# A change to a kernel

A Trainium2 kernel in Tile for eight cores. Each change is traced through the code before it is run; then its result is given, and at the end why.

## The inputs

From the reference program:

~~~python
kernel_name = 'mk_xattn_ffn_d1_seqx_r4_e438a9'
~~~

The reference program's inputs, by name, type and shape, before any split over the cores:

~~~text
x: bfloat16 [8, 512, 256]
ctx_1024: bfloat16 [8, 512, 256]
L0_xattn_Wq: bfloat16 [256, 256]
L0_xattn_bq: bfloat16 [256]
L0_xattn_Wk: bfloat16 [256, 256]
L0_xattn_bk: bfloat16 [256]
L0_xattn_Wv: bfloat16 [256, 256]
L0_xattn_bv: bfloat16 [256]
L0_xattn_gamma: bfloat16 [256]
L0_xattn_beta: bfloat16 [256]
L0_ffn_gate_w: bfloat16 [8, 256]
L0_ffn_expert_w: bfloat16 [8, 256, 256]
~~~

## The kernel

This version passes the check below.

~~~python
from concourse import bass, mybir
BF = mybir.dt.bfloat16
F32 = mybir.dt.float32
I32 = mybir.dt.int32
U32 = mybir.dt.uint32
ALU = mybir.AluOpType
AF = mybir.ActivationFunctionType
ET = mybir.EngineType
def input_shard_spec():
    sp = (("core_a", "core_b", "hbm"), None, None)
    return {"x": sp, "ctx_1024": sp}
def kernel(tc, ins, outs):
    nc = tc.nc
    with (
        tc.sbuf_pool(name="const", bufs=1) as cp,
        tc.sbuf_pool(name="work", bufs=2) as wp,
        tc.sbuf_pool(name="ptile", bufs=8) as pp,
        tc.psum_pool(name="psum", bufs=1) as sp,
        tc.manual_schedule(),
    ):
        _body(tc, nc, ins, outs[0], cp, wp, pp, sp)
def _body(tc, nc, ins, out, cp, wp, pp, sp):
    x, ctx = ins["x"], ins["ctx_1024"]
    x_sb = cp.tile([128, 4, 256], BF, name="x_sb")
    ctxT = cp.tile([128, 2, 512], BF, name="ctxT")
    wk = cp.tile([128, 2, 256], BF, name="wk")
    wq = cp.tile([128, 2, 256], BF, name="wq")
    wvT = cp.tile([128, 2, 256], BF, name="wvT")
    weT = cp.tile([128, 2, 2048], BF, name="weT")
    rows = cp.tile([1, 2, 16, 2, 16], BF, name="rows")
    bvb = cp.tile([128, 256], BF, name="bvb")
    wkD = cp.tile([128, 2, 16, 2, 16], BF, name="wkD")
    wqD = cp.tile([128, 2, 16, 2, 16], BF, name="wqD")
    gb = cp.tile([128, 2, 256], BF, name="gb")
    gw = cp.tile([8, 256], BF, name="gw")
    xr = x[0].rearrange("(c p) f -> p c f", p=128)
    nc.sync.dma_start(out=x_sb[:, 0, :], in_=xr[:, 0, :])
    nc.scalar.dma_start(out=wk[:], in_=ins["L0_xattn_Wk"][:, :].rearrange("(b p) i -> p b i", p=128))
    nc.sync.dma_start_transpose(out=ctxT[:], in_=ctx[0])
    nc.scalar.dma_start(out=wq[:], in_=ins["L0_xattn_Wq"][:, :].rearrange("(b p) i -> p b i", p=128))
    nc.scalar.dma_start(out=x_sb[:, 1, :], in_=xr[:, 1, :])
    nc.sync.dma_start_transpose(out=wvT[:], in_=ins["L0_xattn_Wv"][:, :])
    nc.sync.dma_start_transpose(out=weT[:], in_=ins["L0_ffn_expert_w"][:, :, :].rearrange("e f h -> (e f) h"))
    one1 = cp.tile([128, 128], BF, name="one1")
    onesm = cp.tile([128, 512], BF, name="onesm")
    ident = cp.tile([128, 128], BF, name="ident")
    negI = cp.tile([128, 128], BF, name="negI")
    iota8 = cp.tile([128, 8], F32, name="iota8")
    iotai = cp.tile([128, 8], I32, name="iotai")
    V = cp.tile([128, 4, 16, 32], BF, name="V")
    xb = cp.tile([128, 4, 256], BF, name="xb")
    st1 = cp.tile([128, 4, 6], F32, name="st1")
    mv1 = cp.tile([128, 4, 2], F32, name="mv1")
    rs1 = cp.tile([128, 4], F32, name="rs1")
    xn = cp.tile([128, 4, 256], BF, name="xn")
    KT = cp.tile([128, 4, 512], BF, name="KT")
    QT = cp.tile([128, 4, 512], BF, name="QT")
    xnT = cp.tile([128, 2, 512], BF, name="xnT")
    biasc = cp.tile([128, 8], F32, name="biasc")
    gT = cp.tile([128, 2, 8], BF, name="gT")
    warm = cp.tile([1, 1], F32, name="warm")
    mhalf = cp.tile([128, 4], F32, name="mhalf")
    chk = cp.tile([128, 4], F32, name="chk")
    okc = cp.tile([128, 4], F32, name="okc")
    o3 = cp.tile([128, 258], BF, name="o3")
    everys = [cp.tile([128, 8, 258 if c == 3 else 256], BF, name="ev%d" % c) for c in range(4)]
    ev3 = everys[3]
    okm = cp.tile([128, 1], BF, name="okm")
    flag = cp.tile([1, 1], I32, name="flag")
    nc.vector.memset(one1[:], 1.0)
    nc.vector.memset(onesm[:], 1.0)
    nc.vector.memset(mhalf[:], -0.5)
    nc.scalar.activation(out=warm[:], in_=one1[0:1, 0:1], func=AF.Exp)
    nc.gpsimd.dma_start(out=rows[:, 0], in_=ins["L0_xattn_bk"][:].rearrange("(h d) -> h d", d=16).unsqueeze(1).to_broadcast([16, 2, 16]).unsqueeze(0))
    nc.gpsimd.dma_start(out=rows[:, 1], in_=ins["L0_xattn_bq"][:].rearrange("(h d) -> h d", d=16).unsqueeze(1).to_broadcast([16, 2, 16]).unsqueeze(0))
    nc.gpsimd.affine_select(out=ident[:], in_=one1[:], compare_op=ALU.is_equal, fill=0.0, base=0, pattern=[[-1, 128]], channel_multiplier=1)
    nc.gpsimd.dma_start(out=x_sb[:, 2:4, :], in_=xr[:, 2:4, :])
    nc.gpsimd.dma_start(out=bvb[:], in_=ins["L0_xattn_bv"][:].unsqueeze(0).to_broadcast([128, 256]))
    nc.vector.memset(V[:].rearrange("p a b c -> p (a b c)").bitcast(U32), 0)
    def rstd(dst, var):
        nc.vector.tensor_scalar_add(dst, var, 1e-5)
        nc.gpsimd.tensor_tensor(out=dst, in0=dst, in1=mhalf[:, 0 : dst.shape[1]], op=ALU.pow)
    def ln1a(cs):
        for c in cs:
            nc.vector.bn_stats(st1[:, c, :], x_sb[:, c, :])
        for c in cs:
            nc.vector.bn_aggr(mv1[:, c, :], st1[:, c, :])
        lo, hi = cs[0], cs[-1] + 1
        rstd(rs1[:, lo:hi], mv1[:, lo:hi, 1])
    def ln1b(c):
        nc.vector.tensor_scalar(out=xn[:, c, :], in0=x_sb[:, c, :], scalar1=mv1[:, c, 0:1], scalar2=rs1[:, c : c + 1], op0=ALU.subtract, op1=ALU.mult)
    def wdup(ps, dst, src, h0, h1, eng):
        n = (h1 - h0) * 32
        b0 = h0 // 8
        for kb in range(2):
            nc.tensor.matmul(
                ps[:, kb * n : (kb + 1) * n],
                lhsT=src[:, b0, kb * 128 : (kb + 1) * 128],
                rhs=ident[:, 16 * (h0 - 8 * b0) : 16 * (h1 - 8 * b0)].rearrange("p (h d) -> p h d", d=16).unsqueeze(2).to_broadcast([128, h1 - h0, 2, 16]),
                start=True, stop=True, skip_group_check=True,
            )
        if eng is None:
            return
        sv = ps[:, 0 : 2 * n].rearrange("p (k m) -> p k m", k=2)
        dv = dst[:, :, h0:h1].rearrange("p k h j d -> p k (h j d)")
        if eng == "act":
            nc.scalar.activation(out=dv, in_=sv, func=AF.Copy)
        else:
            nc.vector.tensor_copy(dv, sv)
    def bank(i, shape=(128, 512), dt=F32):
        return sp.tile(list(shape), dt, name="b%d" % i, offset=2048 * i)
    def wdev(ps, dst, c):
        nc.vector.tensor_copy(dst[:, :, 4 * c : 4 * c + 4].rearrange("p k h j d -> p k (h j d)"), ps[:, 0:256].rearrange("p (k m) -> p k m", k=2))
    def dup(ap, c):
        return ap[:, 4 * c : 4 * c + 4].rearrange("p h j d -> p (h j d)")
    def dummy(k, n=512, ps=None):
        ps = ps or bank(6)
        for _ in range(k):
            nc.tensor.matmul(ps[:, 0:n], lhsT=onesm[:, 0:128], rhs=onesm[:, 0:n], start=True, stop=True, skip_group_check=True)
    zero1 = cp.tile([128, 128], BF, name="zero1")
    nc.gpsimd.memset(zero1[:], 0.0)
    def dummyz(c, h, k):
        for _ in range(k):
            nc.tensor.matmul(accs[c][:, 256 * h : 256 * h + 256], lhsT=zero1[:], rhs=onesm[:, 0:256], start=False, stop=False, skip_group_check=True)
    def biases(bps):
        for i in range(2):
            for c in range(4):
                j = 4 * i + c
                nc.tensor.matmul(bps[:, j : j + 1], lhsT=dup(rows[:, i], c), rhs=onesm[0:1, 0:1], start=True, stop=True, skip_group_check=True)
        nc.vector.tensor_copy(biasc[:], bps[:, 0:8])
    def xtr(b, cs):
        n = len(cs) * 128
        ps = bank(b, [128, 2, 256], BF)
        for i, c in enumerate(cs):
            for kb in range(2):
                nc.tensor.transpose(ps[:, kb, i * 128 : (i + 1) * 128], xn[:, c, kb * 128 : (kb + 1) * 128], ident[:])
        nc.vector.tensor_copy(xnT[:, :, cs[0] * 128 : (cs[-1] + 1) * 128], ps[:, :, 0:n])
    pairs = [(0, (0, 1, 2, 3), qq) for qq in range(4)]
    pairs += [(c, (2 * kp, 2 * kp + 1), qh) for c in range(1, 4) for qh in range(2) for kp in range(2)]
    NP = len(pairs)
    def qk(t, S, hls):
        c, kcs, qq = t
        w = 512 // len(kcs)
        for kk, kc in enumerate(kcs):
            for hl in hls:
                o = (hl % 2) * 512 + kk * w
                dst = S[hl // 2][:, o : o + w]
                src = QT[32 * hl : 32 * hl + 32, c, :]
                if c:
                    dst = dst.rearrange("p (q r) -> p q r", r=32)
                    src = src.rearrange("p (r q) -> p q r", q=16)[:, 8 * qq : 8 * qq + 8, :]
                else:
                    src = src[:, qq * 128 : (qq + 1) * 128]
                nc.tensor.matmul(dst, lhsT=KT[32 * hl : 32 * hl + 32, c, kc * 128 : (kc + 1) * 128], rhs=src, start=True, stop=True, skip_group_check=True, tile_position=(32 * hl, 0))
    ring = [0]
    def stile(j=None):
        if j is None:
            j = ring[0] = (ring[0] + 1) % 3
        return sp.tile([128, 1024], F32, name="S%d" % j, offset=4096 * j)
    def ex(S):
        P = pp.tile([128, 1024], BF, name="P")
        nc.scalar.activation(out=P[:], in_=S[:], func=AF.Exp, scale=0.5, bias=-24.0)
        return P
    def pv(acc, P, t):
        c, kcs, qq = t
        w = 512 // len(kcs)
        for kk, kc in enumerate(kcs):
            for hl in range(4):
                o = (hl % 2) * 512 + kk * w
                nc.tensor.matmul(acc[32 * hl : 32 * hl + 32, qq * w : (qq + 1) * w], lhsT=V[:, kc, 4 * c + hl, :], rhs=P[hl // 2][:, o : o + w], start=kc == 0, stop=kc == 3, tile_position=(0, 32 * hl), skip_group_check=True)
    def state(c):
        d = dict(
            zt=wp.tile([128, 16, 32], F32, name="zt%d" % c),
            rec=wp.tile([128, 16], F32, name="rec%d" % c),
            y=wp.tile([128, 256], BF, name="y%d" % c),
            s1=wp.tile([128, 12], F32, name="s1%d" % c),
            m1=wp.tile([128, 2], F32, name="m1%d" % c),
            r1=wp.tile([128, 1], F32, name="r1%d" % c),
            t=wp.tile([128, 256], F32, name="t%d" % c),
            x2=wp.tile([128, 256], BF, name="x2%d" % c),
            s2=wp.tile([128, 6], F32, name="s2%d" % c),
            m2=wp.tile([128, 2], F32, name="m2%d" % c),
            r2=wp.tile([128, 1], F32, name="r2%d" % c),
            sc=wp.tile([128, 8], F32, name="sc%d" % c),
            mx=wp.tile([128, 8], F32, name="mx%d" % c),
            ix=wp.tile([128, 8], U32, name="ix%d" % c),
            oh=wp.tile([128, 8], F32 if c >= 2 else BF, name="oh%d" % c),
            xT=wp.tile([128, 2, 128], BF, name="xT%d" % c),
            o=wp.tile([128, 256], BF, name="o%d" % c),
            sm=wp.tile([128, 1], BF, name="sm%d" % c),
            nt=wp.tile([128, 256], BF, name="nt%d" % c),
            h=wp.tile([128, 256], BF, name="h%d" % c),
            xs=wp.tile([128, 256], F32, name="xs%d" % c),
            gj=wp.tile([128, 16], F32, name="gj%d" % c),
        )
        return d
    def z1(c, d, acc, h):
        zt, rec = d["zt"], d["rec"]
        q = slice(8 * h, 8 * h + 8)
        if c == 0:
            if h == 0:
                nc.vector.transpose(zt[:], acc[:].rearrange("p (r q) -> p q r", q=16))
        else:
            nc.vector.transpose(zt[:, q, :], acc[:, 256 * h : 256 * h + 256].rearrange("p (q r) -> p q r", r=32))
        nc.vector.reciprocal(rec[:, q], zt[:, q, 16])
    def z2(c, d, h, eng):
        zt, rec, y = d["zt"], d["rec"], d["y"]
        q = slice(8 * h, 8 * h + 8)
        f = slice(128 * h, 128 * h + 128)
        eng.tensor_tensor(out=zt[:, q, 0:16], in0=zt[:, q, 0:16], in1=rec[:, q].unsqueeze(2).to_broadcast([128, 8, 16]), op=ALU.mult)
        eng.tensor_tensor(out=y[:, f].rearrange("p (q d) -> p q d", d=16), in0=zt[:, q, 0:16], in1=xn[:, c, f].rearrange("p (q d) -> p q d", d=16), op=ALU.add)
    def z3(d, h):
        nc.vector.bn_stats(d["s1"][:, 6 * h : 6 * h + 6], d["y"][:, 128 * h : 128 * h + 128])
    def stat1(d):
        nc.vector.bn_aggr(d["m1"][:], d["s1"][:])
        rstd(d["r1"][:], d["m1"][:, 1:2])
    def guard(c, d):
        nc.vector.scalar_tensor_tensor(out=d["gj"][:], in0=d["zt"][:, :, 16], scalar=d["m1"][:, 1:2], in1=d["rec"][:], op0=ALU.add, op1=ALU.add, accum_out=chk[:, c : c + 1])
    def x2_pool(c, d):
        nc.vector.tensor_scalar(out=d["nt"][:], in0=d["y"][:], scalar1=d["m1"][:, 0:1], scalar2=d["r1"][:], op0=ALU.subtract, op1=ALU.mult)
        nc.gpsimd.tensor_tensor(out=d["t"][:], in0=d["nt"][:], in1=gb[:, 0, :], op=ALU.mult)
        nc.gpsimd.tensor_tensor(out=d["x2"][:], in0=d["t"][:], in1=xb[:, c, :], op=ALU.add)
    def x2_t(d):
        nc.vector.scalar_tensor_tensor(out=d["t"][:], in0=d["y"][:], scalar=d["m1"][:, 0:1], in1=gb[:, 0, :], op0=ALU.subtract, op1=ALU.mult)
    def x2_dve(c, d, acc_sum):
        with nc.allow_low_precision(reason="row sum feeds a bf16 matmul operand"):
            nc.vector.scalar_tensor_tensor(out=d["x2"][:], in0=d["t"][:], scalar=d["r1"][:], in1=xb[:, c, :], op0=ALU.mult, op1=ALU.add, accum_out=d["sm"][:] if acc_sum else None)
    def stat2a(d):
        nc.vector.bn_stats(d["s2"][:], d["x2"][:])
    def stat2b(d):
        nc.vector.bn_aggr(d["m2"][:], d["s2"][:])
    def stat2c(d):
        rstd(d["r2"][:], d["m2"][:, 1:2])
    def stat2(d):
        nc.vector.bn_stats(d["s2"][:], d["x2"][:])
        nc.vector.bn_aggr(d["m2"][:], d["s2"][:])
        rstd(d["r2"][:], d["m2"][:, 1:2])
    def hnorm(d, xs=True):
        nc.vector.tensor_scalar(out=d["h"][:], in0=d["x2"][:], scalar1=d["m2"][:, 0:1], scalar2=d["r2"][:], op0=ALU.subtract, op1=ALU.mult)
        if xs:
            nc.gpsimd.tensor_tensor(out=d["xs"][:], in0=d["x2"][:], in1=d["h"][:], op=ALU.add)
    def htr(d, b=7, ev=True):
        tp = bank(b, [128, 2, 128], BF)
        for kb in range(2):
            nc.tensor.transpose(tp[:, kb, :], d["h"][:, kb * 128 : (kb + 1) * 128], ident[:])
        d["tp"] = tp
        if ev:
            nc.vector.tensor_copy(d["xT"][:], tp[:])
    def gate(d, gps):
        gate_mm(d, gps)
        gate_dve(d, gps)
    def gate_mm(d, gps):
        for kb in range(2):
            nc.tensor.matmul(gps, lhsT=d["xT"][:, kb, :], rhs=gT[:, kb, :], start=kb == 0, stop=kb == 1, skip_group_check=True)
    def gate_dve(d, gps):
        nc.vector.tensor_copy(d["sc"][:], gps)
        nc.vector.max(d["mx"][:], d["sc"][:])
        nc.vector.max_index(d["ix"][:], d["mx"][:], d["sc"][:])
        nc.vector.tensor_scalar(out=d["oh"][:], in0=iota8[:], scalar1=d["ix"][:, 0:1], scalar2=None, op0=ALU.is_equal)
    def ohb_mm(d, es, b=7):
        if 0 in es:
            d["ohb"] = bank(b, [128, 8, 128], BF)
            d["xm"] = wp.tile([128, 2, 8, 128], BF, name="xm")
        for e in es:
            nc.tensor.transpose(d["ohb"][:, e, :], d["oh"][:, e : e + 1].to_broadcast([128, 128]), ident[:])
    def ohb_tt(d, n, kbs=(0, 1)):
        for kb in kbs:
            nc.vector.tensor_tensor(
                out=d["xm"][:, kb, 4 * n : 4 * n + 4, :],
                in0=d["ohb"][:, 4 * n : 4 * n + 4, :],
                in1=d["xT"][:, kb, :].unsqueeze(1).to_broadcast([128, 4, 128]),
                op=ALU.mult,
            )
    def residual(d, sel):
        nc.tensor.matmul(sel, lhsT=ident[:], rhs=d["x2"][:], start=True, stop=False, skip_group_check=True)
        nc.tensor.matmul(sel, lhsT=ident[:], rhs=d["h"][:], start=False, stop=False, skip_group_check=True)
    def experts_m(d, es, b=7, res=False):
        if 0 in es:
            d["sel"] = bank(b)[:, 0:256]
            if res:
                residual(d, d["sel"])
        for e in es:
            for kb in range(2):
                nc.tensor.matmul(d["sel"], lhsT=d["xm"][:, kb, e, :], rhs=weT[:, kb, e * 256 : (e + 1) * 256], start=e == 0 and kb == 0 and not res, stop=e == 7 and kb == 1, skip_group_check=True)
    def out_h(d):
        nc.vector.tensor_tensor(out=d["o"][:], in0=d["sel"], in1=d["xs"][:], op=ALU.add)
    def exp_mm(d, n, e_):
        for kb in range(2):
            nc.tensor.matmul(e_, lhsT=d["xT"][:, kb, :], rhs=weT[:, kb, n * 512 : (n + 1) * 512], start=kb == 0, stop=kb == 1, skip_group_check=True)
    def exp_sel(d, n, e_, eng):
        tmp = d["tmp%d" % n] = wp.tile([128, 2, 256], BF, name="tmp%d" % n)
        if eng == "act":
            for i in range(2):
                e = 2 * n + i
                nc.scalar.activation(out=tmp[:, i, :], in_=e_[:, i * 256 : (i + 1) * 256], func=AF.Copy, scale=d["oh"][:, e : e + 1])
        else:
            nc.vector.tensor_tensor(out=tmp[:], in0=e_.rearrange("p (e f) -> p e f", e=2), in1=d["oh"][:, 2 * n : 2 * n + 2].unsqueeze(2).to_broadcast([128, 2, 256]), op=ALU.mult)
    def exp_acc(d, n, sel, start, stop):
        for i in range(2):
            nc.tensor.matmul(sel, lhsT=ident[:], rhs=d["tmp%d" % n][:, i, :], start=start and i == 0, stop=stop and i == 1, skip_group_check=True)
    def send(c, o, eng):
        ev = everys[c]
        cc.remote_dma_broadcast_einops(ev[:], o[:], remote_sem=cc.sems[c], repeat="R p f -> S p R f")
        cc.wait_inc(cc.sems[c], 16, acquire=[ev[:]])
        eng.dma_start(out=out[:, c * 128 : (c + 1) * 128, :].rearrange("r p f -> p r f"), in_=ev[:, :, 0:256])
    def wd(ps, dst, src, c, eng="dve"):
        wdup(ps, dst, src, 4 * c, 4 * c + 4, eng)
    def mbank():
        return bank(7)
    def kmm(i, c, ps, o=0, n=512):
        w, src = ((wkD, ctxT), (wqD, xnT))[i]
        for kb in range(2):
            nc.tensor.matmul(ps[:, 0:n], lhsT=dup(w[:, kb], c), rhs=src[:, kb, o : o + n], start=kb == 0, stop=kb == 1, skip_group_check=True)
    def kev(i, c, ps, o=0, n=512, eng="dve"):
        dst = (KT, QT)[i][:, c, o : o + n]
        bias = biasc[:, 4 * i + c : 4 * i + c + 1]
        if eng == "act":
            nc.scalar.activation(out=dst, in_=ps[:, 0:n], func=AF.Identity, bias=bias, scale=1.0)
        else:
            nc.vector.tensor_scalar(out=dst, in0=ps[:, 0:n], scalar1=bias, scalar2=None, op0=ALU.add)
    def vmm(kc, ps):
        for kb in range(2):
            nc.tensor.matmul(ps, lhsT=ctxT[:, kb, kc * 128 : (kc + 1) * 128], rhs=wvT[:, kb, :], start=kb == 0, stop=kb == 1, skip_group_check=True)
    def vev(kc, ps):
        nc.vector.tensor_tensor(out=V[:, kc, :, 0:16], in0=ps.rearrange("p (h d) -> p h d", h=16), in1=bvb[:].rearrange("p (h d) -> p h d", h=16), op=ALU.add)
    dummy(4)
    ln1a([0])
    wps = bank(4)
    wd(wps, wkD, wk, 0, "act")
    dummy(2)
    ln1b(0)
    biases(bank(7))
    nc.vector.bn_stats(st1[:, 1, :], x_sb[:, 1, :])
    xtr(3, [0])
    wps = bank(5)
    wd(wps, wqD, wq, 0, "act")
    b0, b1, b2 = bank(0), bank(1), bank(2)
    kmm(0, 0, b0, 0, 256)
    kev(0, 0, b0, 0, 256, "act")
    nc.vector.bn_stats(st1[:, 2, :], x_sb[:, 2, :])
    nc.vector.bn_aggr(mv1[:, 1, :], st1[:, 1, :])
    rstd(rs1[:, 1:2], mv1[:, 1:2, 1])
    kmm(0, 0, b1, 256, 256)
    kmm(1, 0, b2, 0, 128)
    kev(1, 0, b2, 0, 128)
    kev(0, 0, b1, 256, 256, "act")
    ln1b(1)
    S = [stile(0), stile(1)]
    qk(pairs[0], S, (0, 1))
    qk(pairs[0], S, (2, 3))
    nc.gpsimd.dma_start(out=gb[:, 0, :], in_=ins["L0_xattn_gamma"][:].unsqueeze(0).to_broadcast([128, 256]))
    nc.vector.bn_stats(st1[:, 3, :], x_sb[:, 3, :])
    for c in (2, 3):
        nc.vector.bn_aggr(mv1[:, c, :], st1[:, c, :])
    xtr(4, [1])
    rstd(rs1[:, 2:4], mv1[:, 2:4, 1])
    b5 = bank(5)
    dummy(2, 512, b5)
    kmm(1, 0, b5, 128, 128)
    kev(1, 0, b5, 128, 128)
    nc.gpsimd.dma_start(out=gb[:, 1, :], in_=ins["L0_xattn_beta"][:].unsqueeze(0).to_broadcast([128, 256]))
    dummy(2, 512)
    ln1b(2)
    ln1b(3)
    nc.gpsimd.dma_start(out=gw[:], in_=ins["L0_ffn_gate_w"][:, :])
    nc.gpsimd.iota(iotai[:], [[1, 8]], base=0, channel_multiplier=0)
    cctx = tc.collective(replica_groups=[list(range(8))], shared_outs=[e[:] for e in everys], sems=4)
    cc = cctx.__enter__()
    T = {}
    D = {}
    accs = {}
    Ps = {}
    def do_pv(k):
        c = pairs[k][0]
        if c not in accs:
            accs[c] = bank(6)
        pv(accs[c], Ps[k], pairs[k])
    def slot(n):
        if n == 0:
            T["wk"] = bank(7)
            wd(T["wk"], wkD, wk, 1, None)
            T["wq"] = bank(4)
            wd(T["wq"], wqD, wq, 1, None)
            dummy(3, 512, bank(5))
        elif n == 1:
            xtr(6, [2, 3])
            wdev(T["wk"], wkD, 1)
            T["m"] = bank(5)
            kmm(1, 0, T["m"], 256, 256)
            kev(1, 0, T["m"], 256, 256)
        elif n == 2:
            wdev(T["wq"], wqD, 1)
            T["k"] = bank(6)
            kmm(0, 1, T["k"])
        elif n == 3:
            kev(0, 1, T["k"])
            T["q"] = bank(7)
            kmm(1, 1, T["q"])
            wd(bank(5), wkD, wk, 2)
        elif n == 4:
            kev(1, 1, T["q"])
            T["v0"] = bank(4)
            vmm(0, T["v0"][:, 0:256])
            vmm(1, T["v0"][:, 256:512])
            wd(bank(6), wqD, wq, 2)
        elif n == 5:
            vev(0, T["v0"][:, 0:256])
            vev(1, T["v0"][:, 256:512])
            T["v1"] = bank(7)
            vmm(2, T["v1"][:, 0:256])
            vmm(3, T["v1"][:, 256:512])
            wd(bank(6), wkD, wk, 3)
            nc.vector.memset(V[:, :, :, 16:17], 1.0)
        elif n == 6:
            vev(2, T["v1"][:, 0:256])
            vev(3, T["v1"][:, 256:512])
            for c in range(4):
                nc.gpsimd.tensor_tensor(out=xb[:, c, :], in0=x_sb[:, c, :], in1=gb[:, 1, :], op=ALU.add)
        elif n == 7:
            do_pv(0)
            T["m"] = bank(7)
            wd(T["m"], wqD, wq, 3, None)
            gps = T["m"][:, 256:272]
            for b in range(2):
                nc.tensor.matmul(gps[:, b * 8 : b * 8 + 8], lhsT=gw[:, b * 128 : (b + 1) * 128], rhs=ident[0:8, 0:8], start=True, stop=True, skip_group_check=True)
            wdev(T["m"], wqD, 3)
            nc.vector.tensor_copy(gT[:], gps.rearrange("p (b e) -> p b e", b=2))
            nc.vector.tensor_copy(iota8[:], iotai[:])
            nc.vector.tensor_scalar(out=negI[:], in0=ident[:], scalar1=-1.0 / 256.0, scalar2=None, op0=ALU.mult)
        elif n == 8:
            do_pv(1)
            do_pv(2)
            T["m"] = bank(7)
            kmm(0, 2, T["m"])
            kev(0, 2, T["m"])
        elif n == 9:
            do_pv(3)
        elif n == 10:
            d = D[0] = state(0)
            z1(0, d, accs[0], 0)
            z1(0, d, accs[0], 1)
            T["m"] = bank(7)
            kmm(1, 2, T["m"])
            kev(1, 2, T["m"])
            z2(0, d, 0, nc.gpsimd)
            z2(0, d, 1, nc.gpsimd)
        elif n == 11:
            do_pv(4)
        elif n == 12:
            do_pv(5)
            T["m"] = bank(7)
            kmm(0, 3, T["m"])
            kev(0, 3, T["m"])
            z3(D[0], 0)
            z3(D[0], 1)
            stat1(D[0])
            x2_t(D[0])
        elif n == 13:
            D[1] = state(1)
            z1(1, D[1], accs[1], 0)
            x2_dve(0, D[0], False)
            z2(1, D[1], 0, nc.gpsimd)
        elif n == 14:
            T["m"] = bank(7)
            kmm(1, 3, T["m"])
            do_pv(6)
        elif n == 15:
            dummyz(1, 1, 3)
            stat2(D[0])
            kev(1, 3, T["m"])
        elif n == 16:
            do_pv(7)
            hnorm(D[0])
            z1(1, D[1], accs[1], 1)
            z2(1, D[1], 1, nc.vector)
        elif n == 17:
            z3(D[1], 0)
            z3(D[1], 1)
            stat1(D[1])
            dummy(1, 512, bank(7))
        elif n == 18:
            do_pv(8)
            htr(D[0])
            x2_t(D[1])
            dummyz(2, 0, 1)
        elif n == 20:
            do_pv(9)
            T["g"] = bank(7)[:, 0:8]
            gate_mm(D[0], T["g"])
            x2_dve(1, D[1], False)
            gate_dve(D[0], T["g"])
            D[2] = state(2)
            z1(2, D[2], accs[2], 0)
            z2(2, D[2], 0, nc.gpsimd)
            stat2a(D[1])
        elif n == 21:
            stat2b(D[1])
            guard(0, D[0])
            stat2c(D[1])
        elif n == 22:
            ohb_mm(D[0], range(8))
            do_pv(10)
            ohb_tt(D[0], 0)
            ohb_tt(D[0], 1)
        elif n == 23:
            guard(1, D[1])
            dummyz(2, 1, 1)
            z3(D[2], 0)
        elif n == 24:
            do_pv(11)
            experts_m(D[0], (0, 1))
            hnorm(D[1], False)
        elif n == 25:
            experts_m(D[0], (2, 3))
            z1(2, D[2], accs[2], 1)
            z2(2, D[2], 1, nc.vector)
        elif n == 26:
            do_pv(12)
            experts_m(D[0], (4, 5))
            z3(D[2], 1)
            stat1(D[2])
        elif n == 27:
            experts_m(D[0], (6, 7))
            x2_t(D[2])
        elif n == 28:
            do_pv(13)
            D[3] = state(3)
            z1(3, D[3], accs[3], 0)
            out_h(D[0])
            htr(D[1])
            x2_dve(2, D[2], False)
            send(0, D[0]["o"], nc.sync)
            z2(3, D[3], 0, nc.gpsimd)
        elif n == 29:
            stat2a(D[2])
        elif n == 30:
            do_pv(14)
            gate(D[1], bank(7)[:, 0:8])
            ohb_mm(D[1], range(8), 4)
            z3(D[3], 0)
            ohb_tt(D[1], 0)
            ohb_tt(D[1], 1)
    eb = {}
    for k in range(NP):
        nS = None
        early_ = k < 3
        P0 = ex(S[0])
        if k + 1 < NP:
            if early_:
                nS = [stile(0), stile(1)]
            else:
                if k == 3:
                    ring[0] = 1
                nS = [stile(), stile()]
            qk(pairs[k + 1], nS, (0, 1) if early_ else (0, 1, 2, 3))
        slot(2 * k)
        P1 = ex(S[1])
        if early_:
            qk(pairs[k + 1], nS, (2, 3))
        Ps[k] = (P0, P1)
        S = nS
        slot(2 * k + 1)
    d1, d2, d3 = D[1], D[2], D[3]
    V_, A_ = nc.vector, nc.scalar
    do_pv(15)
    zt3, rec3 = d3["zt"], d3["rec"]
    V_.transpose(zt3[:, 8:16, :], accs[3][:, 256:512].rearrange("p (q r) -> p q r", r=32))
    stat2b(d2)
    stat2c(d2)
    V_.reciprocal(rec3[:, 8:16], zt3[:, 8:16, 16])
    guard(2, d2)
    z2(3, d3, 1, V_)
    hnorm(d2, False)
    z3(d3, 1)
    experts_m(d1, (0, 1, 2, 3), 5, True)
    htr(d2, 7, False)
    A_.activation(out=d2["xT"][:], in_=d2["tp"][:], func=AF.Copy)
    experts_m(d1, (4, 5, 6, 7), 5, True)
    g2 = bank(7)[:, 0:8]
    gate_mm(d2, g2)
    A_.activation(out=d1["o"][:], in_=d1["sel"], func=AF.Copy)
    V_.bn_aggr(d3["m1"][:], d3["s1"][:])
    rstd(d3["r1"][:], d3["m1"][:, 1:2])
    send(1, d1["o"], nc.sync)
    x2_t(d3)
    x2_dve(3, d3, True)
    gate_dve(d2, g2)
    eb[2] = [bank(0), bank(1), bank(2), bank(3)]
    exp_mm(d2, 0, eb[2][0][:])
    exp_mm(d2, 1, eb[2][1][:])
    m = bank(6)
    for kb in range(2):
        sl = m[:, kb * 128 : (kb + 1) * 128]
        nc.tensor.matmul(sl, lhsT=d3["x2"][:, kb * 128 : (kb + 1) * 128], rhs=ident[:], start=True, stop=False, skip_group_check=True)
        nc.tensor.matmul(sl, lhsT=d3["sm"][:].to_broadcast([128, 128]), rhs=negI[:], start=False, stop=True, skip_group_check=True)
    A_.activation(out=d3["xT"][:], in_=m[:, 0:256].rearrange("p (k q) -> p k q", k=2), func=AF.Copy)
    exp_mm(d2, 2, eb[2][2][:])
    g3 = bank(7)[:, 0:8]
    gate_mm(d3, g3)
    exp_mm(d2, 3, eb[2][3][:])
    for n in range(3):
        exp_sel(d2, n, eb[2][n][:], "act")
    guard(3, d3)
    V_.tensor_copy(d3["sc"][:], g3)
    V_.tensor_scalar(out=okc[:], in0=chk[:], scalar1=1e30, scalar2=None, op0=ALU.is_le)
    V_.max(d3["mx"][:], d3["sc"][:])
    with nc.allow_low_precision(reason="0 or 1"):
        V_.tensor_reduce(out=o3[:, 256:258], in_=okc[:].unsqueeze(1).to_broadcast([128, 2, 4]), axis=mybir.AxisListType.X, op=ALU.min)
    V_.max_index(d3["ix"][:], d3["mx"][:], d3["sc"][:])
    V_.tensor_scalar(out=d3["oh"][:], in0=iota8[:], scalar1=d3["ix"][:, 0:1], scalar2=None, op0=ALU.is_equal)
    sel2 = bank(4)[:, 0:256]
    d2["sel"] = sel2
    eb[3] = [bank(5), bank(6), bank(7), bank(0)]
    residual(d2, sel2)
    exp_mm(d3, 0, eb[3][0][:])
    exp_mm(d3, 1, eb[3][1][:])
    exp_mm(d3, 2, eb[3][2][:])
    exp_acc(d2, 0, sel2, False, False)
    exp_mm(d3, 3, eb[3][3][:])
    exp_acc(d2, 1, sel2, False, False)
    sel = bank(1)[:, 0:256]
    nc.tensor.matmul(sel, lhsT=ident[:], rhs=d3["x2"][:], start=True, stop=False, skip_group_check=True)
    exp_acc(d2, 2, sel2, False, False)
    exp_sel(d3, 0, eb[3][0][:], "dve")
    stat2a(d3)
    exp_sel(d3, 1, eb[3][1][:], "dve")
    stat2b(d3)
    stat2c(d3)
    exp_sel(d3, 2, eb[3][2][:], "dve")
    exp_sel(d3, 3, eb[3][3][:], "act")
    exp_sel(d2, 3, eb[2][3][:], "act")
    for n in (0, 1, 3, 2):
        exp_acc(d3, n, sel, False, n == 2)
    exp_acc(d2, 3, sel2, False, True)
    mr = wp.tile([128, 1], F32, name="mr")
    xq = wp.tile([128, 256], BF, name="xq")
    nc.vector.tensor_tensor(out=mr[:], in0=d3["m2"][:, 0:1], in1=d3["r2"][:], op=ALU.mult)
    nc.vector.tensor_scalar(out=xq[:], in0=d3["x2"][:], scalar1=mr[:], scalar2=None, op0=ALU.subtract)
    nc.vector.scalar_tensor_tensor(out=o3[:, 0:256], in0=sel, scalar=d3["r2"][:], in1=xq[:], op0=ALU.mult, op1=ALU.add)
    send(3, o3, nc.sync)
    A_.activation(out=d2["o"][:], in_=sel2, func=AF.Copy)
    send(2, d2["o"], nc.scalar)
    cctx.__exit__(None, None, None)
    with nc.allow_low_precision(reason="0 or 1"):
        nc.vector.tensor_reduce(out=okm[:], in_=ev3[:, :, 256], axis=mybir.AxisListType.X, op=ALU.min)
    fps = bank(7)[0:1, 0:1]
    nc.tensor.matmul(fps, lhsT=okm[:], rhs=onesm[:, 0:1], start=True, stop=True, skip_group_check=True)
    nc.vector.tensor_scalar(out=flag[:], in0=fps, scalar1=127.5, scalar2=None, op0=ALU.is_lt)
    fv = nc.values_load(flag[:], min_val=0, max_val=1)
    QTf = QT[:].rearrange("p c q -> p (c q)")
    KTf = KT[:].rearrange("p c q -> p (c q)")
    xnf = xn[:].rearrange("p c f -> p (c f)")
    xbf = xb[:].rearrange("p c f -> p (c f)")
    def exact_chunk(c, V2, oall):
        Qc = wp.tile([128, 512], BF, name="e_q")
        Kc = wp.tile([128, 512], BF, name="e_k")
        Vc = wp.tile([128, 4, 128], BF, name="e_v")
        nc.gpsimd.tensor_copy(Qc[:], QTf[:, bass.ds(c * 512, 512)])
        nc.gpsimd.tensor_copy(Kc[:], KTf[:, bass.ds(c * 512, 512)])
        nc.gpsimd.tensor_copy(Vc[:], V2[:].rearrange("p k h d -> p k (h d)")[:, :, bass.ds(c * 128, 128)])
        acc = bank(6)
        for hl in range(4):
            g = slice(32 * hl, 32 * hl + 32)
            for qt in range(4):
                S = bank(qt % 2)
                nc.tensor.matmul(S[:], lhsT=Qc[g, qt * 128 : (qt + 1) * 128], rhs=Kc[g, :], start=True, stop=True, skip_group_check=True, tile_position=(32 * hl, 0))
                s_ok = wp.tile([128, 512], F32, name="e_ok")
                okn = wp.tile([128, 512], I32, name="e_okn")
                mxr = wp.tile([128, 1], F32, name="e_mx")
                P = wp.tile([128, 512], BF, name="e_p")
                PT = wp.tile([128, 4, 128], BF, name="e_pt")
                nc.gpsimd.memset(s_ok[:], float("-inf"))
                s_sb = wp.tile([128, 512], F32, name="e_s")
                nc.scalar.activation(out=s_sb[:], in_=S[:], func=AF.Copy)
                nc.vector.tensor_tensor(out=okn[:], in0=s_sb[:], in1=s_sb[:], op=ALU.is_equal)
                nc.vector.copy_predicated(s_ok[:], okn[:], s_sb[:])
                nc.vector.tensor_reduce(out=mxr[:], in_=s_ok[:], axis=mybir.AxisListType.X, op=ALU.max)
                nc.gpsimd.tensor_scalar(out=mxr[:], in0=mxr[:], scalar1=-0.5, scalar2=None, op0=ALU.mult)
                nc.scalar.activation(out=P[:], in_=s_ok[:], func=AF.Exp, bias=mxr[:], scale=0.5)
                tp = bank(2 + qt % 2, [128, 4, 128], BF)
                for kc in range(4):
                    nc.tensor.transpose(tp[:, kc, :], P[:, kc * 128 : (kc + 1) * 128], ident[:])
                nc.vector.tensor_copy(PT[:], tp[:])
                for kc in range(4):
                    nc.tensor.matmul(acc[g, qt * 128 : (qt + 1) * 128], lhsT=Vc[:, kc, g], rhs=PT[:, kc, :], start=kc == 0, stop=kc == 3, tile_position=(0, 32 * hl), skip_group_check=True)
        d = state(3)
        zt, rec, y = d["zt"], d["rec"], d["y"]
        za = wp.tile([128, 16, 16], F32, name="e_za")
        zb = wp.tile([128, 16, 16], F32, name="e_zb")
        zok = wp.tile([128, 16, 16], I32, name="e_zok")
        nc.vector.transpose(zt[:], acc[:].rearrange("p (r q) -> p q r", q=16))
        nc.vector.reciprocal(rec[:], zt[:, :, 16])
        nc.vector.tensor_tensor(out=za[:], in0=zt[:, :, 0:16], in1=rec[:].unsqueeze(2).to_broadcast([128, 16, 16]), op=ALU.mult)
        nc.vector.tensor_tensor(out=zok[:], in0=za[:], in1=za[:], op=ALU.is_equal)
        nc.gpsimd.memset(zb[:], 0.0)
        nc.vector.copy_predicated(zb[:], zok[:], za[:])
        nc.vector.tensor_tensor(out=y[:], in0=zb[:].rearrange("p q d -> p (q d)"), in1=xnf[:, bass.ds(c * 256, 256)], op=ALU.add)
        z3(d, 0)
        z3(d, 1)
        stat1(d)
        x2_t(d)
        nc.vector.scalar_tensor_tensor(out=d["x2"][:], in0=d["t"][:], scalar=d["r1"][:], in1=xbf[:, bass.ds(c * 256, 256)], op0=ALU.mult, op1=ALU.add)
        stat2(d)
        hnorm(d)
        htr(d)
        gate(d, bank(7)[:, 0:8])
        d["oh"] = wp.tile([128, 8], BF, name="e_oh")
        nc.vector.tensor_scalar(out=d["oh"][:], in0=iota8[:], scalar1=d["ix"][:, 0:1], scalar2=None, op0=ALU.is_equal)
        ohb_mm(d, range(8))
        ohb_tt(d, 0)
        ohb_tt(d, 1)
        experts_m(d, range(8))
        nc.vector.tensor_tensor(out=oall[:, bass.ds(c * 256, 256)], in0=d["sel"], in1=d["xs"][:], op=ALU.add)
    with tc.If(fv != 0, preferred_fallthrough_block=False):
        V2 = cp.tile([128, 4, 16, 32], BF, name="V2")
        vok = cp.tile([128, 4, 16, 32], mybir.dt.int16, name="vok")
        oall = cp.tile([128, 1024], BF, name="oall")
        eall = cp.tile([128, 8, 1024], BF, name="eall")
        nc.vector.tensor_tensor(out=vok[:], in0=V[:], in1=V[:], op=ALU.is_equal)
        nc.vector.memset(V2[:].rearrange("p a b c -> p (a b c)").bitcast(U32), 0)
        nc.vector.copy_predicated(V2[:], vok[:], V[:])
        with tc.For_i(0, 4, 1) as c:
            exact_chunk(c, V2, oall)
        with tc.collective(replica_groups=[list(range(8))], shared_outs=[eall[:]], sems=1) as cc:
            (recv,) = cc.sems
            cc.remote_dma_broadcast_einops(eall[:], oall[:], remote_sem=recv, repeat="R p f -> S p R f")
            cc.wait_inc(recv, 16, acquire=[eall[:]])
        for c in range(4):
            nc.sync.dma_start(out=out[:, c * 128 : (c + 1) * 128, :].rearrange("r p f -> p r f"), in_=eall[:, :, c * 256 : (c + 1) * 256])
~~~

## The check

Each version is built for the chip and then run in the instruction-level simulator with its race detector on. The run must end, and the outputs must be finite and agree with the reference within bounds. A version can fail by a data race, a semaphore race, a deadlock, NaN or inf, wrong values, a read of memory that it has not written, or a refusal by the build. The simulator fills memory that was never written with NaN and refuses most reads of bytes that still belong to an earlier tile. Tile gives a tile its slot at its first write; tiles of one tag take their slots in the order in which the code first writes them, while other ready work may be reordered; a deadlock over slots is found when the kernel is built.

## Change 1, to the kernel above

~~~diff
--- before.py
+++ after.py
@@ -184,7 +184,7 @@
             sc=wp.tile([128, 8], F32, name="sc%d" % c),
             mx=wp.tile([128, 8], F32, name="mx%d" % c),
             ix=wp.tile([128, 8], U32, name="ix%d" % c),
-            oh=wp.tile([128, 8], F32 if c >= 2 else BF, name="oh%d" % c),
+            oh=wp.tile([128, 8], F32 if c >= 1 else BF, name="oh%d" % c),
             xT=wp.tile([128, 2, 128], BF, name="xT%d" % c),
             o=wp.tile([128, 256], BF, name="o%d" % c),
             sm=wp.tile([128, 1], BF, name="sm%d" % c),
@@ -465,7 +465,7 @@
             kmm(1, 3, T["m"])
             do_pv(6)
         elif n == 15:
-            dummyz(1, 1, 3)
+            dummyz(1, 1, 2)
             stat2(D[0])
             kev(1, 3, T["m"])
         elif n == 16:
@@ -524,22 +524,21 @@
             x2_t(D[2])
         elif n == 28:
             do_pv(13)
+            out_h(D[0])
+            htr(D[1])
             D[3] = state(3)
             z1(3, D[3], accs[3], 0)
-            out_h(D[0])
-            htr(D[1])
+            z2(3, D[3], 0, nc.gpsimd)
             x2_dve(2, D[2], False)
+            gate(D[1], bank(7)[:, 0:8])
             send(0, D[0]["o"], nc.sync)
-            z2(3, D[3], 0, nc.gpsimd)
-        elif n == 29:
-            stat2a(D[2])
         elif n == 30:
             do_pv(14)
-            gate(D[1], bank(7)[:, 0:8])
-            ohb_mm(D[1], range(8), 4)
+            eb[1] = [bank(4), bank(5), bank(0), bank(1)]
+            exp_mm(D[1], 0, eb[1][0][:])
+            exp_mm(D[1], 1, eb[1][1][:])
+            stat2a(D[2])
             z3(D[3], 0)
-            ohb_tt(D[1], 0)
-            ohb_tt(D[1], 1)
     eb = {}
     for k in range(NP):
         nS = None
@@ -572,22 +571,29 @@
     z2(3, d3, 1, V_)
     hnorm(d2, False)
     z3(d3, 1)
-    experts_m(d1, (0, 1, 2, 3), 5, True)
-    htr(d2, 7, False)
-    A_.activation(out=d2["xT"][:], in_=d2["tp"][:], func=AF.Copy)
-    experts_m(d1, (4, 5, 6, 7), 5, True)
+    for n in range(4):
+        exp_sel(d1, n, eb[1][n][:], "act")
+    exp_mm(d1, 2, eb[1][2][:])
+    exp_mm(d1, 3, eb[1][3][:])
+    sel1 = d1["sel"] = bank(2)[:, 0:256]
+    residual(d1, sel1)
+    exp_acc(d1, 0, sel1, False, False)
+    htr(d2, 7, True)
+    exp_acc(d1, 1, sel1, False, False)
     g2 = bank(7)[:, 0:8]
     gate_mm(d2, g2)
-    A_.activation(out=d1["o"][:], in_=d1["sel"], func=AF.Copy)
+    eb[2] = [bank(3), bank(4), bank(5), bank(0)]
+    exp_mm(d2, 0, eb[2][0][:])
+    exp_acc(d1, 2, sel1, False, False)
+    exp_acc(d1, 3, sel1, False, True)
+    exp_mm(d2, 1, eb[2][1][:])
+    A_.activation(out=d1["o"][:], in_=sel1, func=AF.Copy)
     V_.bn_aggr(d3["m1"][:], d3["s1"][:])
     rstd(d3["r1"][:], d3["m1"][:, 1:2])
     send(1, d1["o"], nc.sync)
     x2_t(d3)
     x2_dve(3, d3, True)
     gate_dve(d2, g2)
-    eb[2] = [bank(0), bank(1), bank(2), bank(3)]
-    exp_mm(d2, 0, eb[2][0][:])
-    exp_mm(d2, 1, eb[2][1][:])
     m = bank(6)
     for kb in range(2):
         sl = m[:, kb * 128 : (kb + 1) * 128]
@@ -608,9 +614,9 @@
         V_.tensor_reduce(out=o3[:, 256:258], in_=okc[:].unsqueeze(1).to_broadcast([128, 2, 4]), axis=mybir.AxisListType.X, op=ALU.min)
     V_.max_index(d3["ix"][:], d3["mx"][:], d3["sc"][:])
     V_.tensor_scalar(out=d3["oh"][:], in0=iota8[:], scalar1=d3["ix"][:, 0:1], scalar2=None, op0=ALU.is_equal)
-    sel2 = bank(4)[:, 0:256]
+    sel2 = bank(1)[:, 0:256]
     d2["sel"] = sel2
-    eb[3] = [bank(5), bank(6), bank(7), bank(0)]
+    eb[3] = [bank(2), bank(6), bank(7), bank(3)]
     residual(d2, sel2)
     exp_mm(d3, 0, eb[3][0][:])
     exp_mm(d3, 1, eb[3][1][:])
@@ -618,7 +624,7 @@
     exp_acc(d2, 0, sel2, False, False)
     exp_mm(d3, 3, eb[3][3][:])
     exp_acc(d2, 1, sel2, False, False)
-    sel = bank(1)[:, 0:256]
+    sel = bank(4)[:, 0:256]
     nc.tensor.matmul(sel, lhsT=ident[:], rhs=d3["x2"][:], start=True, stop=False, skip_group_check=True)
     exp_acc(d2, 2, sel2, False, False)
     exp_sel(d3, 0, eb[3][0][:], "dve")
~~~

### Trace

1. Hunks in order.
 - `state`: `oh1` goes from BF16 to F32, in pool `wp`.
 - Slot 15: `dummyz(1, 1, 3)` becomes 2, touching PSUM bank 6.
 - Slots 28 to 30: `out_h`/`htr` move ahead of `state(3)`/`z1`; `gate(D[1])` moves to slot 28 on bank 7; `stat2a(D[2])` moves to slot 30; `ohb_mm`/`ohb_tt` for D[1] go; `eb[1]` takes banks 4, 5, 0, 1, with `exp_mm` for n = 0 and 1.
 - After the loop: `experts_m(d1)` is replaced by `exp_sel`, `exp_mm` 2 and 3, `residual` and `exp_acc` into `sel1` on bank 2; `htr(d2)` evacuates on the vector engine; `eb[2]` moves to banks 3, 4, 5, 0, and its first two `exp_mm` come earlier.
 - Tail: `sel2` moves to bank 1, `eb[3]` to banks 2, 6, 7, 3, and `sel` to bank 4.

2. `oh1` dtype. `exp_sel(..., "act")` passes `scale=d["oh"][:, e : e + 1]`, a per-partition pointer operand in SBUF, now F32 for c = 1. The writer is `gate_dve`, whose `tensor_scalar` with `is_equal` writes 1.0 or 0.0. Does anything still transpose `oh1` against the BF16 `ident`? `ohb_mm(D[1], ...)` was the only such use and is removed; the exact path builds its own BF16 `e_oh`. This closes.

3. `dummyz(1, 1, 2)`. Each matmul adds `zero1` times ones with `start=False`, so one fewer adds one zero fewer. No value changes.

4. Slot 28. `do_pv(13)` completes pair 13, which is c = 3, qh = 0, kp = 1, so half 0 of `accs[3]` is complete before `z1(3, D[3], accs[3], 0)`. `out_h(D[0])` reads D[0]'s `sel` in bank 7, and only then does `htr(D[1])` take a new bank 7 tile. `htr` copies to `xT`, and `gate(D[1], bank(7)[:, 0:8])` reads that copy. The bank 7 tiles run sel, tp, scores, each read before its successor is written. `h` of D[1] was written in slot 24. Closes.

5. Score ring at the end. At k = 3, `ring[0] = 1` gives pair 4 the tiles (S2, S0); pair 5 takes (S1, S2), pair 6 (S0, S1), and so on with period three. Pair 13 is (S2, S0), pair 14 (S1, S2), pair 15 (S0, S1). At k = 15, `P0 = ex(S[0])` reads S0 (banks 0 and 1), then slot 30 runs, then `P1 = ex(S[1])` reads S1 (banks 2 and 3).
 In slot 30, `exp_mm(D[1], 0, ...)` and `exp_mm(D[1], 1, ...)` write banks 4 and 5, which were S2, last read by the second `ex` at k = 14. `xT` of D[1] exists from slot 28. Is `eb` bound when slot 30 runs? `eb = {}` precedes the loop that calls `slot`, so the closure finds it. Closes.
 `bank(0)` and `bank(1)` are only named in slot 30; nothing there writes `eb[1][2]` or `eb[1][3]`.

6. First lines after the loop that use `eb[1]`:
 `for n in range(4): exp_sel(d1, n, eb[1][n][:], "act")`, followed by `exp_mm(d1, 2, eb[1][2][:])` and `exp_mm(d1, 3, eb[1][3][:])`.
 By hand: n = 0 reads bank 4, written in slot 30. n = 1 reads bank 5, written in slot 30. n = 2 emits two activations with `in_=e_[:, i * 256 : (i + 1) * 256]` on `eb[1][2]`, the new bank 0 tile. Who has written that tile? The calls for D[1] are n = 0 and 1 in slot 30, and n = 2 and 3 below this loop. None precedes the read. For n = 3, the bank 1 tile is in the same position.

7. Could dependency tracking put the matmul first? Tile tracks read-after-write from the order in which the code issues accesses, and the body is under `tc.manual_schedule()`. The matmul traced later therefore becomes a write after the read, so any ordering edge it gets runs from the activation to the matmul. No earlier write of these tile objects exists for the activation to wait on. A tile receives its slot at its first write, so at this read `eb[1][2]` holds no slot of its own; the bytes at offset 0 are pair 15's S0 scores, under the other tile `S0`. This is a read of a tile never written, over another tile's data. It does not depend on timing.

8. Could the old bytes at offset 0 be harmless? They are scores of pair 15, not expert products, so even an unchecked read would put wrong data in `tmp2` and `tmp3`, which `exp_acc(d1, 2, ...)` and `exp_acc(d1, 3, ...)` add into `sel1`. The simulator refuses such a read earlier than that.

9. `sel1` on bank 2. S1 was last read by `ex(S[1])` at k = 15. `residual` starts with `start=True`, and the following `exp_acc` calls use False, with the last one stopping. One group occupies the bank. Closes.

10. `eb[2]` and the tail. Bank 3 follows S1; bank 4 follows `eb[1][0]`, read by `exp_sel` 0; bank 5 follows `eb[1][1]`; bank 0 follows `eb[1][2]`. `htr(d2, 7, True)` writes `xT` before `gate_mm(d2, g2)` and `exp_mm(d2, 0, ...)`. `sel2` on bank 1 follows `eb[1][3]`; `eb[3]` on bank 2 follows the `o` activation that reads `sel1`; bank 3 follows `exp_sel(d2, 0)`; `sel` on bank 4 follows `exp_sel(d2, 1)`. `eb[2][3]` on bank 0 is read late by `exp_sel(d2, 3)`, and no later tile of the fast path takes bank 0 first. All of these reuses read before they rewrite.

11. `tmp0` to `tmp3` have two buffers and now three users: d1, d2, d3. The third needs d1's release, and d1's last reader is `exp_acc` on the tensor engine, issued well before `exp_sel(d3, ...)`. No cycle of slots appears.

12. Ranking. The bank reuse, the `tmp` slots and the dtype change all close. What remains is step 6: `exp_sel` for n = 2 and 3 is issued ahead of the only `exp_mm` that writes its operand, on every schedule. The build might object to the unslotted tile first, but the kind of fault is a read of unwritten or foreign bytes. The forecast is failure at the activation reading `eb[1][2]`.

Verdict before the run: it reads memory that it has not written, or goes out of bounds (chance of passing: 3 in 100).

### Result

The version read memory that it had not written, or went out of bounds.

~~~text
concourse.bass_interp.WorkerFailure: Worker process crashed during simulation: 1 (exit code 1), 2 (exit code 1), 3 (exit code 1), 4 (exit code 1), 5 (exit code 1), 6 (exit code 1), 7 (exit code 1), 8 (exit code 1)
Worker 1 raised RuntimeError: Attempt to read data for psum tensor b0_957 (id: 75) accessed memory that's potentially conflicting with
- S0_883 (line 159, id: 69)
(The other workers' errors are in this exception's `raised`, and on stderr.)
~~~

## Trying a fix

Step 6 found this fault. The message's `b0_957` is `eb[1][2]`, the bank 0 tile, and `S0_883` is the last score tile of step 7. A repair has to write banks 0 and 1 before the `exp_sel` loop; both `exp_mm` calls move, which also cures n = 3.

~~~diff
--- before.py
+++ after.py
@@ -572,8 +572,8 @@
     hnorm(d2, False)
     z3(d3, 1)
+    exp_mm(d1, 2, eb[1][2][:])
+    exp_mm(d1, 3, eb[1][3][:])
     for n in range(4):
         exp_sel(d1, n, eb[1][n][:], "act")
-    exp_mm(d1, 2, eb[1][2][:])
-    exp_mm(d1, 3, eb[1][3][:])
     sel1 = d1["sel"] = bank(2)[:, 0:256]
     residual(d1, sel1)
~~~

Both products are now written after the last `ex` of S0 and before the activations that read them. Their inputs, `xT` of D[1] and `weT`, are ready. No tile or byte is added. The remaining risk is a second fault in the reused banks or in the `tmp` slots, which the crash could have hidden; every such reuse still reads the old tile before rewriting it, so a pass is likely. Chance of passing: 93 in 100.

The patched version passed the check.

The pass confirms that the early reads were the only fault the check met. It bears on the bank and `tmp` reuses only as a whole, since no hunk was tested alone, and the patched version was not run on a chip. The patch cures the fault: each engine keeps its own instruction order, the matmuls no longer wait for the activations, and no part of the change is given up.

## Why change 1 failed

The deciding rule is the check's: most reads of bytes that still belong to an earlier tile are refused, an activation's like this one included, and a tile gets its slot at its first write. Before the change, chunk 1 went through `experts_m`, whose matmuls were all traced before the activation that read `d1["sel"]`; chunks 2 and 3 still issue each `exp_mm` before its `exp_sel`.

A chip running the failing order would give wrong values: nothing makes the activation wait for a matmul traced later, so `tmp2` and `tmp3` would take old scores into `sel1` (not run).

The trace in hindsight. The forecast was right. Step 6 decided it by listing the writers of `eb[1][2]` before the read; steps 7 and 8 named the conflicting S0 tile, as the message does. Step 11 holds as well: each of `tmp0` to `tmp3` served d2 and d3 before, so d1 makes three users, and d1's last reader, `exp_acc`, is issued before `exp_sel(d3, ...)`. For `tmp3` the third user is d2, since `exp_sel(d3, 3, ...)` comes before `exp_sel(d2, 3, ...)`; d1's last reader is issued before both. The result settles step 12's doubt whether the build would object first: the simulation workers raised the error. The failing run did not test the bank reuses of steps 9 and 10; the patched version's pass agrees with them.

To carry over. Most reads of a tile, an activation's like this one included, need a write of the bytes they read earlier in the code. Where a loop reads a list of tiles, check this for each index separately, above all where the writes are split between an earlier slot and later code.
